# A change to a kernel

A Trainium2 kernel in raw Bass. Each change is traced through the code before it is run; then its result is given, and at the end why.

## The inputs

From the reference program:

~~~python
kernel_name = 'mk_adaln_ffn_d1_seqx_r8_1971d6'
~~~

The reference program's inputs, by name, type and shape:

~~~text
x: float32 [32, 128, 128]
fside_BxS_0: float32 [32, 128]
itok_BxSxS_0_4: int32 [32, 128, 128]
fside_BxSxS_0: float32 [32, 128, 128]
cond_2048: float32 [32, 256]
mask_BxS_ff1: float32 [32, 128]
mask_BxS_ff0: float32 [32, 128]
L0_cond_init_mem: float32 [1, 128]
L0_cond_w_qin: float32 [128, 128]
L0_cond_b_qin: float32 [128]
L0_cond_w_pl: float32 [128, 128]
L0_cond_b_pl: float32 [128]
L0_cond_w_pc: float32 [128, 128]
L0_cond_b_pc: float32 [128]
L0_cond_w_q: float32 [128, 384]
L0_cond_b_q: float32 [128]
L0_cond_w_k: float32 [128, 384]
L0_cond_b_k: float32 [128]
L0_cond_w_v: float32 [128, 384]
L0_cond_b_v: float32 [128]
L0_cond_w_pk: float32 [128, 128]
L0_cond_b_pk: float32 [128]
L0_cond_w_pv: float32 [128, 128]
L0_cond_b_pv: float32 [128]
L0_cond_w_mu: float32 [128, 256]
L0_cond_b_mu: float32 [128]
L0_cond_w_cb: float32 [128, 256]
L0_cond_b_cb: float32 [128]
L0_ffn_in_proj_w: float32 [384, 128]
L0_ffn_in_proj_b: float32 [384]
L0_ffn_out_proj_w: float32 [128, 128]
L0_ffn_out_proj_b: float32 [128]
L0_ffn_ln1_g: float32 [128]
L0_ffn_ln1_b: float32 [128]
L0_ffn_ln2_g: float32 [128]
L0_ffn_ln2_b: float32 [128]
L0_ffn_w_group: float32 [128, 4]
L0_ffn_b_group: float32 [4]
L0_ffn_w_expert: float32 [4, 128, 2]
L0_ffn_b_expert: float32 [4, 2]
L0_ffn_w1: float32 [8, 128, 256]
L0_ffn_b1: float32 [8, 256]
L0_ffn_w2: float32 [8, 256, 128]
L0_ffn_b2: float32 [8, 128]
~~~

## The kernel

This version passes the check below. Parts that the changes do not touch are left out, as marked.

~~~python
from contextlib import ExitStack
import numpy as np
import concourse.bass as bass
from concourse import mybir
F32 = mybir.dt.float32
BF16 = mybir.dt.bfloat16
I32 = mybir.dt.int32
ALU = mybir.AluOpType
ACT = mybir.ActivationFunctionType
AX_X = mybir.AxisListType.X
B, N, D = 32, 128, 128
TOK = B * N
GB = 4
G = B // GB
GT = GB * N
T_ITER = 4
TYPES = 4
ALPHA = 0.2
# ... lines 19 to 40 stand in the diff
STRIP = 32
# ... lines 42 to 54 stand in the diff
DUMMY = EXPERTS * REGION
# ... lines 56 to 93 stand in the diff
    with ExitStack() as ctx:
        def sb(name, shape, dt=F32):
            return ctx.enter_context(nc.sbuf_tensor(name, shape, dt))
        def sem(name):
            return ctx.enter_context(nc.semaphore(name))
        x_t = sb("x_t", [128, TOK])
        ctx_t = sb("ctx_t", [128, TOK])
        w = sb("w", [128, NW])
        cst = sb("cst", [128, NC])
        rowv = sb("rowv", [128, NR])
# ... lines 104 to 111 left out
        k_m, q_m = (room_v[:, at * TOK:(at + 1) * TOK].rearrange("p (a i n) -> p a i n", a=2, i=PER_R)
                    for at in range(2))
# ... lines 114 to 129 left out
        def Bf(*shape, dt=F32):
            return carve("b", shape, dt)
# ... lines 132 to 173 left out
        xc_s = Bf(128, 4, GT)
        v_a = Bf(128, 2, GB, VROW)
        nmp = Bf(128, 2, PER_R, N, dt=BF16)
        q_s = Bf(128, 2, GT)
        k_s = Bf(128, 2, GT)
        o_n = Bf(128, 2, D)
# ... lines 180 to 188 stand in the diff
        nm = sb("nm", [128, 2, HEADS])
# ... lines 190 to 192 left out
        stats = sb("stats", [128, GB, 6])
# ... lines 194 to 201 stand in the diff
        pick = sb("pick", [128, GB, 4])
# ... lines 203 to 238 left out
        row_i = sb("row_i", [128, SLOTS], I32)
# ... lines 240 to 246 stand in the diff
        ht_s = Cf(128, 2, FF)
# ... lines 248 to 257 left out
        ones_h = sb("ones_h", [128, 128], BF16)
        def W(name, c=0, n=D):
            a = WCOLS[name][0] + c * D
            return w[:, a:a + n]
        def bias(name):
            a = WCOLS["bias"][0] + BIAS[name]
            return w[:, a:a + 1]
        def C(name):
            a, b = CCOLS[name]
            return cst[:, a:b]
        def R(name):
            a, b = RCOLS[name]
            return rowv[:, a:b]
        def bank(name, shape, dt=F32):
            return ctx.enter_context(nc.psum_tensor(name, shape, dt))
        SC = bank("SC", [128, ROWS_R, GT])
        ST = bank("ST", [128, ROWS_R, GT])
        four = lambda ap: ap.rearrange("p (a n) -> p a n", a=4)
        T0, T1 = four(SC[:, 0, :]), four(SC[:, 1, :])
        V = SC[:, 2:4, :].rearrange("p r (a c) -> p (r a) c", c=256)
        PC, PT, M, U = ST[:, 0, :], four(ST[:, 1, :]), four(ST[:, 2, :]), ST[:, 3, :]
# ... lines 279 to 281 left out
        OT = SC[:, 0, :]
        OQ = SC[:, 1, :]
# ... lines 284 to 296 stand in the diff
         cv_ready, ckw2_ready, bkw2_ready, bqw1_ready, fold_mm, fold_ready, qfold_mm, kbias_mm,
# ... lines 298 to 312 left out
        def S(name):
            if name not in sems:
                sems[name] = sem(name)
            return sems[name]
        STEPS = T_ITER * G
        LEAD = 2
        FLOW = range(-LEAD, B + 1)
        def group(u, back):
            g, b = divmod(u, GB)
            return (g + back, b, 0 <= g + back < G)
        def batch(v):
# ... lines 324 to 333 stand in the diff
                for g in range(G):
# ... lines 335 to 350 left out
        def _(sp):
# ... lines 352 to 361 left out
            def load_rows(p):
                if p >= 2:
                    sp.wait_ge(S(f"scattered{p % 2}"), 16 * GB * (p // 2))
# ... lines 365 to 367 left out
                load_rows(p)
# ... lines 369 to 375 stand in the diff
            load_rows(6)
            def load_tile(k):
                at = sp.value_load(row_i[0:1, k:k + 1], min_val=0, max_val=DUMMY)
                if k >= RING:
                    sp.wait_ge(S("fin_ready"), k - RING + 1)
# ... lines 381 to 406 left out
        def _(pool):
# ... lines 408 to 430 left out
                pool.tensor_tensor(vx[:, bs, :], vx[:, bs, :], R("bv").unsqueeze(1).broadcast_to([128, GB, D]), ALU.add)\
# ... lines 432 to 451 left out
            for par in range(2):
                ones = v_a[:, par, :, 0:HEADS * VW].rearrange("p b (h c) -> p b h c", c=VW)[:, :, :, HD]
# ... lines 454 to 459 stand in the diff
                bc = lambda n: R(n).unsqueeze(1).broadcast_to([128, GB, D])
                row = rows[:, p % 2, :, :]
                pool.tensor_tensor(x1_g[:, :, :], xn[:, :, :], bc("ln1g"), ALU.mult).then_inc(S("x1g_ready"), 1)
                pool.wait_ge(S("x1g_ready"), p + 1)
                pool.wait_ge(S(f"in_rows{p % 2}"), 16 * (p // 2 + 1))
                pool.tensor_tensor(row[:, :, 0:D], x1_g[:, :, :], bc("ln1b"), ALU.add).then_inc(S("row_x1"), 1)
                pool.tensor_tensor(row[:, :, D:2 * D], row[:, :, D:2 * D], bc("ln2b"), ALU.add).then_inc(S("row_x1"), 1)
                pool.tensor_copy(row[:, :, 2 * D + 1:2 * D + 2].bitcast(I32),
                                 id_s[:, p * GB:(p + 1) * GB].unsqueeze(2)).then_inc(S("row_x1"), 1)
            def scatter(p):
                pool.wait_ge(S("route_chain"), (p + 1) * ROUTE)
                pool.wait_ge(S("row_x1"), 3 * (p + 1)).then_inc(S("passed"), 1)
                for b in range(GB):
                    pool.indirect_dma_start(sorted_rows, bass.IndirectOffsetOnAxis(ap=slot_i[:, p % 2, b:b + 1], axis=0),
                                            rows[:, p % 2, b, :], None, bounds_check=DUMMY - 1, oob_is_err=False)\
                        .then_inc(S(f"scattered{p % 2}"), 16)
# ... lines 476 to 481 left out
            def mask_queries(g):
                pool.wait_ge(S("query_ready"), g + 1)
                for i in (0, 1):
                    pool.tensor_tensor(q_m[:, g % 2, i, :], q_s[:, g % 2, :],
                                       C("hmask")[:, i:i + 1].broadcast_to([128, GT]), ALU.mult)\
                        .then_inc(S("qm_pool"), 1)
# ... lines 488 to 513 left out
            pool.wait_ge(S("va_zero"), 2)
# ... lines 515 to 521 stand in the diff
                    mask_keys(nxt, (0, 1, 2))
                if u == GB - 1:
                    pads()
# ... lines 525 to 548 stand in the diff
                t = k - 3
                if 0 <= t < SLOTS:
                    pool.wait_ge(S(f"in_tile{t % RING}"), turn_of(t, RING))
                    if t >= RING:
                        pool.wait_ge(S(f"sent{(t - RING) % 4}"), turn_of(t - RING, 4)).then_inc(S("passed"), 1)
# ... lines 554 to 563 left out
        def _(pe):
# ... lines 565 to 725 left out
            def cond(g, out):
                pe.matmul(out, W("cb", 0), x_t[:, g * GT:(g + 1) * GT], start=True, stop=False)
                pe.matmul(out, W("cb", 1), ctx_t[:, g * GT:(g + 1) * GT], start=False, stop=True)\
                    .then_inc(S("cond_mm"), 1)
# ... lines 730 to 735 left out
            def value(g, out):
                for b in range(GB):
                    mm = pe.matmul(out[:, b * N:(b + 1) * N], xc_s[:, g % 4, b * N:(b + 1) * N], W("wi", 2),
                                   start=True, stop=True)
                mm.then_inc(S("value_mm"), 1)
            def scores(v):
# ... lines 742 to 748 left out
                for r in range(ROWS_R):
                    at = slice(STRIP * r, STRIP * (r + 1))
                    mm = pe.matmul(SC[:, r, :], q_s[at, g % 2, b * N:(b + 1) * N],
                                   k_m[at, g % 2, :, b * N:(b + 1) * N], start=True, stop=True)
                    if r % 2:
                        mm.then_inc(S("s_mm"), 1)
            def turned_scores(v):
# ... lines 756 to 763 stand in the diff
                              q_m[at, g % 2, :, b * N:(b + 1) * N], start=True, stop=False)
                pe.wait_ge(S("mt_out"), v + 1)
                for r in range(ROWS_R):
                    at = slice(STRIP * r, STRIP * (r + 1))
                    mm = pe.matmul(ST[:, r, :], ones_h[at, :], rhs_m[at, v % 2, :], start=False, stop=True)
# ... lines 769 to 786 left out
            def turn_outputs(v):
                pe.wait_ge(S("o_out"), v + 1)
                for i in range(PER_R):
                    mm = pe.transpose(OQ[:, i * N:(i + 1) * N], o_raw[:, v % 2, i * N:(i + 1) * N], C("ident"))
                mm.then_inc(S("oq_mm"), 1)
            def turn_heads(v):
                pe.wait_ge(S("on_ready"), v + 1)
                pe.transpose(ON, o_n[:, v % 2, :], C("ident")).then_inc(S("on_mm"), 1)
# ... lines 795 to 813 stand in the diff
                          start=True, stop=False)
                for b in range(GB - 1):
                    later = GB - 1 - b
                    pe.matmul(Y1[:, (b + 1) * EXPERTS:GB * EXPERTS].rearrange("p (b e) -> p b e", b=later),
                              ones_h[:, :], oh_h[:, b, :].unsqueeze(1).broadcast_to([128, later, EXPERTS]),
                              start=False, stop=False)
                pe.matmul(Y1[:, 0:GB * EXPERTS].rearrange("p (b e) -> p b e", b=GB), ones_h[:, :],
                          cs_h[:, :].unsqueeze(1).broadcast_to([128, GB, EXPERTS]), start=False, stop=True)\
                    .then_inc(S("rank_mm"), 1)
# ... lines 823 to 833 left out
            def lower_banks_free(u):
# ... lines 835 to 840 left out
                if batch(u - 5):
                    pe.wait_ge(S("h_ready"), u - 4)
# ... lines 843 to 887 stand in the diff
            rounds(pe, step)
            pe.wait_ge(S("halves_ready"), 2)
            for u in FLOW:
# ... lines 891 to 901 left out
                if batch(u + LEAD):
# ... lines 903 to 908 stand in the diff
                    pe.wait_ge(S("tops_ready"), 2 * (u + LEAD + 1))
                if batch(u + 1):
# ... lines 911 to 919 stand in the diff
                for _ in range(n):
                    pe.matmul(four(bank), before_h[:, :], ones_h[:, :].unsqueeze(1).broadcast_to([128, 4, N]),
                              start=True, stop=True)
            def rest(k):
                if k == 0:
# ... lines 925 to 927 left out
# ... lines 928 to 955 stand in the diff
                t = k - 4
                if 0 <= t < SLOTS:
# ... lines 958 to 968 stand in the diff
                                       w2_s[:, bass.ds(e * FF + f * D, D)], start=False, stop=(f == 1))
                    mm.then_inc(S("y_mm"), 1)
                t = k - 2
                if 0 <= t < SLOTS:
                    if t == 0:
                        pe.wait_ge(S("ex_ready"), 2 * B - 1)
                    if t == 1:
# ... lines 976 to 982 stand in the diff
                        mm = pe.matmul(HT[t % 2][:, f * N:(f + 1) * N], w1_r[:, t % 4, f * 128:(f + 1) * 128],
                                       xt_s[:, t % 2, :], start=True, stop=True)
                    mm.then_inc(S("ht_mm"), 1)
# ... lines 986 to 994 left out
                    pe.transpose(XT[k % 2], tile_s[:, k % RING, 0:D], C("ident")).then_inc(S("xt_mm"), 1)
        @block.vector
        def _(dve):
# ... lines 998 to 1015 left out
            dve.tensor_copy(ident_h[:, :], C("ident")).then_inc(consts_ready, 1)
# ... lines 1017 to 1041 left out
            dve.tensor_scalar(ctx_t[:, :], mask_b[:, :], bias("init"), None, ALU.mult).then_inc(ctx_done, G)
# ... lines 1043 to 1088 left out
                    dve.tensor_scalar(t_rhs[:, i, :], sel_s[:, :], C("kmask")[:, i:i + 1], C("qind")[:, i:i + 1],
                                      ALU.mult, ALU.add)
                for b in range(GB // 2):
                    op = dve.tensor_scalar(t_lhs[:, b, :], sel_s[:, :], C("isq")[:, b:b + 1], C("isk")[:, b:b + 1],
                                           ALU.mult, ALU.add)
# ... lines 1094 to 1137 left out
            def step(t, g, front, ahead):
# ... lines 1139 to 1149 left out
                if ahead:
# ... lines 1151 to 1160 stand in the diff
                dst = v_a[:, g % 2, :, 0:HEADS * VW].rearrange("p b (h c) -> p b h c", c=VW)
# ... lines 1162 to 1174 left out
            def normalise(v):
# ... lines 1176 to 1184 left out
                dve.tensor_tensor(o_n[:, v % 2, :].rearrange("p (j i c) -> p j i c", j=ROWS_R, i=PER_R),
                                  o[:, :, :, 0:HD],
                                  rden[:, :].rearrange("p (j i) -> p j i", j=ROWS_R).unsqueeze(3)
                                  .broadcast_to([128, ROWS_R, PER_R, HD]), ALU.mult).then_inc(S("on_ready"), 1)
            def residual_out(v):
                g, b = divmod(v, GB)
# ... lines 1191 to 1201 stand in the diff
                    op = dve.bn_aggr(mv[:, b, :], stats[:, b, :])
# ... lines 1203 to 1217 stand in the diff
                for n in links:
# ... lines 1219 to 1227 stand in the diff
                        op = dve.tensor_tensor(dg[:, :, :], lg[:, :, 0:4], bc(gm[:, :], 4), ALU.subtract)
                    elif n == 3:
                        op = dve.scalar_tensor_tensor(pick[:, :, :], dg[:, :, :], 0.0, per_batch(C("pref"), 4),
                                                      ALU.is_equal, ALU.mult)
# ... lines 1232 to 1249 left out
                        op = dve.tensor_tensor(oh_h[:, :, :], per_batch(C("iota"), EXPERTS), bc(ev[:, :], EXPERTS),
                                               ALU.is_equal)
# ... lines 1252 to 1279 left out
            dve.tensor_copy(before_h[:, :], C("before")).then_inc(S("halves_ready"), 1)
            dve.tensor_copy(ones_h[:, :], C("ones")).then_inc(S("halves_ready"), 1)
# ... lines 1282 to 1326 left out
                then(dve.tensor_tensor(pad_at[:, :], cnt[:, :], C("base"), ALU.add))
                dve.tensor_copy(pad_i[:, :], pad_at[:, :]).then_inc(S("pads_known"), 1)
            def last_table():
                then(dve.tensor_tensor(full[:, :, :], C("start").unsqueeze(1).broadcast_to([128, EXPERTS, 32]),
                                       wide(cnt[:, :]), ALU.is_lt))
                then(dve.tensor_reduce(spare[:, :], full[:, :, :], AX_X, ALU.add))
# ... lines 1333 to 1408 stand in the diff
                last, fresh = k - LAST, k - 4
# ... lines 1410 to 1438 left out
        def _(act):
# ... lines 1440 to 1531 left out
            def query_out(g, src):
                act.wait_ge(S("query_mm"), g + 1)
                act.activation(q_s[:, g % 2, :], src, ACT.Identity, scale=float(HD) ** -0.5, bias=iq_s[:, :])\
                    .then_inc(S("query_ready"), 1)
            def key_out(g, src):
                act.wait_ge(S("key_mm"), g + 1)
# ... lines 1538 to 1545 stand in the diff
                for pair in range(2):
# ... lines 1547 to 1554 left out
            def tops_turned(v):
# ... lines 1556 to 1558 left out
                act.activation(rhs_m[:, v % 2, :], MT, ACT.Copy).then_inc(S("mt_out"), 1)
            def heads_turned(v):
                if v >= 2:
# ... lines 1562 to 1571 stand in the diff
                act.activation(ee[:, :], nd[:, :], ACT.Exp).then_inc(S("gate_exps"), 1)
            act.activation(iq_s[:, :], bias("iq"), ACT.Copy, scale=float(HD) ** -0.5).then_inc(S("iq_ready"), 1)
# ... lines 1574 to 1576 left out
            for u in FLOW:
# ... lines 1578 to 1590 stand in the diff
                    key_out(later, Y0)
                if batch(u - 1):
                    outputs_out(u - 1)
                if batch(u + 1):
# ... lines 1595 to 1617 stand in the diff
                        act.dma_start(sorted_rows[bass.ds(at, N), :], pad_row[:, :]).then_inc(S("padded"), 16)
            act.wait_ge(S("pad_ready"), 2)
            act.wait_ge(S("eps_ready"), 1)
            act.wait_ge(S("in_experts"), 48)
# ... lines 1622 to 1665 left out
def layouts(a):
# ... lines 1667 to 1669 left out
    def chunks(m):
        return m.reshape(m.shape[0], -1, 128).transpose(2, 1, 0).reshape(128, -1)
    cols = np.zeros((128, 24), np.float32)
# ... lines 1673 to 1690 stand in the diff
            "mask": np.ascontiguousarray(a["mask_BxS_ff1"].reshape(1, TOK)),
# ... lines 1692 to 1700 left out
~~~

## The check

Each version is built for the chip and then run in the instruction-level simulator with its race detector on. The run must end, and the outputs must be finite and agree with the reference within bounds. A version can fail by a data race, a semaphore race, a deadlock, NaN or inf, wrong values, a read of memory that it has not written, or a refusal by the build. The simulator fills memory that was never written with NaN and refuses most reads of bytes that still belong to an earlier tile.

## Change 1, to the kernel above

~~~diff
--- before.py
+++ after.py
@@ -19,22 +19,25 @@
 BIG = float(2.0 ** 53)
 NPART = 3
 QK = 2 * TYPES
+GROUPS_E, EXPERTS, FF = 4, 8, 256
+LOGITS = GROUPS_E + EXPERTS
 WCOLS = {}
 def _columns():
     at = 0
     for name, n in (("bias", 24), ("fside", B), ("qin", D), ("qt", T_ITER * D), ("pk", D), ("pv", D),
                     ("w1t", TYPES), ("w2t", TYPES), ("wk", 3 * D), ("wq", 3 * D), ("v", 3 * D), ("pl", D), ("pc", D),
-                    ("mu", 2 * D), ("cb", 2 * D), ("wi", 3 * D), ("wo", D), ("gate", D)):
+                    ("mu", 2 * D), ("cb", 2 * D), ("wi", 3 * D), ("wo", D), ("wog", LOGITS),
+                    ("gate", LOGITS), ("wow", D)):
         WCOLS[name] = (at, at + n)
         at += n
     return at
 NW = _columns()
 BIAS = {n: i for i, n in enumerate(("qin", "pl", "pc", "q", "k", "mu", "cb", "pk", "pv", "qt0", "qt1", "qt2",
-                                    "qt3", "init", "iq", "ik", "ln1g", "ln1b"))}
+                                    "qt3", "init", "iq", "ik", "ln1g", "ln1b", "bo"))}
 NW_FIRST = WCOLS["wk"][0]
-RCOLS = {"iv": (0, 128), "bo": (128, 256), "ln1g": (256, 384), "ln1b": (384, 512), "ln2g": (512, 640),
-         "ln2b": (640, 768), "gate": (768, 780), "bv": (780, 908)}
-NR = 908
+RCOLS = {"iv": (0, 128), "bo": (128, 256), "bog": (256, 268), "ln1g": (268, 396), "ln1b": (396, 524),
+         "ln2g": (524, 652), "ln2b": (652, 780), "gate": (780, 792), "bv": (792, 920)}
+NR = 920
 HEADS = 16
 HD = D // HEADS
 VW = HD + 1
@@ -42,13 +45,11 @@
 ROWS_R = D // STRIP
 PER_R = HEADS // ROWS_R
 VROW = 192
-EXPERTS, FF = 8, 256
-GROUPS_E = 4
 REGION = TOK + N
 ROW = 260
 TILES = TOK // N + EXPERTS - 1
 SLOTS = TILES
-COUNTED = 5
+COUNTED = 6
 FIRST = -((EXPERTS * (N - 1) - COUNTED * GT) // N)
 LATER = SLOTS - FIRST
 RING = 10
@@ -56,38 +57,45 @@
 W1ROW = FF + FF // 128
 FAR = 1 << 20
 EPS = 1e-5
-CCOLS = {"ident": (0, 128), "ones": (128, 256), "kmask": (256, 260), "qind": (260, 264), "isq": (264, 268),
-         "isk": (268, 272), "hmask": (272, 288), "pref": (288, 292), "iota": (292, 300), "base": (300, 308),
-         "half": (308, 312), "before": (312, 440), "start": (440, 472), "upto": (472, 536), "tile": (536, 576),
-         "regionT": (576, 584)}
-NC = 584
+CCOLS = {}
+def _constants():
+    at = 0
+    for name, n in (("ident", 128), ("gdir", LOGITS), ("ones", 128), ("kmask", 4), ("qind", 4), ("isq", 4), ("isk", 4),
+                    ("hmask", PER_R), ("pref", 4), ("iota", 8), ("base", 8), ("half", 4), ("before", 128),
+                    ("start", 32), ("upto", 64), ("tile", 40), ("less", NPART - 1)):
+        CCOLS[name] = (at, at + n)
+        at += n
+    return at
+NC = _constants()
 WORK = 17024
 def shape_constants():
     c = np.zeros((128, NC), np.float32)
-    c[:, 0:128] = np.eye(128)
-    c[:, 128:256] = 1.0
+    at = {n: c[:, a:b] for n, (a, b) in CCOLS.items()}
+    at["ident"][:] = np.eye(128)
+    at["ones"][:] = 1.0
     for row in range(128):
         b, r = divmod(row, 32)
         part, j = divmod(r, QK)
         if part >= NPART:
             continue
         if j < TYPES:
-            c[row, 260 + j] = 1.0
-            c[row, 264 + b] = 1.0
+            at["qind"][row, j] = 1.0
+            at["isq"][row, b] = 1.0
         else:
-            c[row, 256 + j - TYPES] = 1.0
-            c[row, 268 + b] = 1.0
+            at["kmask"][row, j - TYPES] = 1.0
+            at["isk"][row, b] = 1.0
     for p in range(128):
-        c[p, 272 + p // HD % PER_R] = 1.0
-    c[:, 288:292] = np.arange(GROUPS_E, 0, -1)
-    c[:, 292:300] = np.arange(EXPERTS) - EXPERTS
-    c[:, 300:308] = np.arange(EXPERTS) * REGION
-    c[:, 308:312] = -0.5
-    c[:, 312:440] = np.triu(np.ones((128, 128)), 1)
-    c[:, 440:472] = np.arange(32) * N
-    c[:, 472:536] = np.tril(np.ones((8, 8))).reshape(-1)
-    c[:, 536:576] = np.arange(40)
-    c[:, 576:584] = REGION
+        at["hmask"][p, p // HD % PER_R] = 1.0
+    at["pref"][:] = np.arange(GROUPS_E, 0, -1)
+    at["iota"][:] = np.arange(EXPERTS) - EXPERTS
+    at["base"][:] = np.arange(EXPERTS) * REGION
+    at["half"][:] = -0.5
+    at["before"][:] = np.triu(np.ones((128, 128)), 1)
+    at["start"][:] = np.arange(32) * N
+    at["upto"][:] = np.tril(np.ones((8, 8))).reshape(-1)
+    at["tile"][:] = np.arange(40)
+    for n in range(1, NPART):
+        at["less"][n:, n - 1] = -1.0
     return c
 def build(nc, x, xT, adj, mask, weights, rowvecs, consts, ids, w1, w2, b2, out):
     sorted_rows = nc.dram_tensor("sorted_rows", (DUMMY + N, ROW), F32, kind="Internal").ap()
@@ -180,9 +188,8 @@
         o_t = Bf(128, 2, N)
         rhs_m = Bf(128, 2, GT, dt=BF16)
         o_raw = Bf(128, 2, GT)
-        h_s = Bf(128, 2, GB, D)
+        h_s = Bf(128, 2, GB, D + LOGITS)
         xn = Bf(128, GB, D)
-        x1_t = Bf(128, GT)
         x1_g = Bf(128, GB, D)
         rows = Bf(128, 2, GB, ROW)
         pad_row = Bf(128, ROW)
@@ -194,8 +201,11 @@
         mv = sb("mv", [128, GB, 2])
         ve = sb("ve", [128, GB])
         rstd = sb("rstd", [128, GB])
+        shift1 = sb("shift1", [128, GB])
+        gsum = sb("gsum", [128, 2, LOGITS])
+        lgr = sb("lgr", [128, GB, LOGITS])
         id_s = sb("id_s", [128, B], I32)
-        lg = sb("lg", [128, GB, 12])
+        lg = sb("lg", [128, GB, LOGITS])
         gm = sb("gm", [128, GB])
         dg = sb("dg", [128, GB, 4])
         eg = sb("eg", [128, GB, 4])
@@ -240,7 +250,9 @@
         exp_i = sb("exp_i", [128, SLOTS], I32)
         pad_i = sb("pad_i", [128, EXPERTS], I32)
         w1_s, w2_s = x_t[:, 0:EXPERTS * W1ROW], ctx_t[:, 0:EXPERTS * FF]
-        b2_s = ctx_t[0:1, EXPERTS * FF:EXPERTS * (FF + D)]
+        b2_s = ctx_t[0:NPART, EXPERTS * FF:EXPERTS * (FF + D)]
+        b2_left = x_t[0:NPART, EXPERTS * W1ROW:EXPERTS * (W1ROW + D)]
+        b2_h = ctx_t[0:NPART, EXPERTS * (FF + D):EXPERTS * (FF + D) + EXPERTS * D // 2].bitcast(BF16)
         tile_s = Cf(128, RING, ROW)
         xt_s = Cf(128, 2, D)
         w1_r = Cf(128, 4, W1ROW)
@@ -284,13 +296,13 @@
         MT = SC[:, 2, 0:GT // 2].bitcast(BF16)
         ON = SC[:, 3, 0:N]
         Y0, Y1 = ST[:, 0, :], ST[:, 1, :]
-        HB = ST[:, 2, 0:N]
+        HB = ST[:, 2, 0:D + LOGITS]
         XT = [SC[:, 2, 0:D], SC[:, 1, 0:D]]
         HT = [ST[:, 0, 0:FF], SC[:, 0, 0:FF]]
         YB = [ST[:, 3, 0:D], SC[:, 3, 0:D]]
         HBANK = [ST[:, 0, :], SC[:, 0, :]]
-        TAILED = 10
-        Y2 = ST[:, 2, :]
+        def fillers(t):
+            return 10 if t == 0 else 3 if t < 12 or FIRST - 2 <= t < FIRST + 6 else 1
         in_w, in_w2, in_x, in_adj, in_mask, in_c, in_bv = (sem(n) for n in (
             "in_w", "in_w2", "in_x", "in_adj", "in_mask", "in_c", "in_bv"))
         (z_chain, cmd_mm, cmd_ready, ck_mm, cv_mm, ck_ready,
@@ -324,10 +336,8 @@
             return 0 <= v < B
         def turn_of(k, n):
             return 16 * (k // n + 1)
-        def gate_bank(p):
-            return Y2 if p == G - 1 else Y1
         ROUTE = 23
-        TOP_LINK, DIFF_LINK, HOT_LINK, RANK_LINK, SUM_LINK = 1, 11, 13, 16, 17
+        DIFF_LINK, HOT_LINK, RANK_LINK, SUM_LINK = 11, 13, 16, 17
         LAST = 6
         def rounds(eng, step):
             with eng.Fori(0, T_ITER - 1) as t:
@@ -369,7 +379,7 @@
             sp.wait_ge(S("cond_mm"), G)
             sp.dma_start(w1_s, w1).then_inc(S("in_experts"), 16)
             sp.dma_start(w2_s, w2).then_inc(S("in_experts"), 16)
-            sp.dma_start(b2_s, b2).then_inc(S("in_experts"), 16)
+            sp.dma_start(b2_s, b2.broadcast_to([NPART, EXPERTS * D])).then_inc(S("in_experts"), 16)
             load_rows(5)
             sp.wait_ge(S("pad_ready"), 2)
             sp.dma_start(sorted_rows[DUMMY:DUMMY + N, :], pad_row[:, :]).then_inc(S("padded"), 16)
@@ -454,6 +464,8 @@
                 pool.memset(ones, 1.0).then_inc(S("va_ones"), 1)
             def norm1_power(p):
                 pool.wait_ge(S("var_ready"), p + 1)
+                if p >= 1:
+                    pool.wait_ge(S("xn_ready"), p)
                 pool.tensor_tensor(rstd[:, :], ve[:, :], C("half"), ALU.pow).then_inc(S("rstd_ready"), 1)
             def rows_x1(p):
                 pool.wait_ge(S("xn_ready"), p + 1)
@@ -515,7 +527,6 @@
             for u in FLOW:
                 nxt, b, more = group(u, 1)
                 norm, _, normed = group(u, -2)
-                sent, _, ranked = group(u, -3)
                 if b == 0 and normed:
                     norm1_power(norm)
                 if b == 0 and more and nxt > 0:
@@ -525,24 +536,22 @@
                 if b == 1 and more and nxt > 0:
                     mask_keys(nxt, (3,))
                     mask_queries(nxt)
-                if b == 2 and ranked:
-                    scatter(sent)
+                if b == 2 and normed:
+                    rows_x1(norm)
                 if b == 3 and normed:
-                    rows_x1(norm)
+                    scatter(norm)
                 if batch(u + LEAD):
                     top_parts(u + LEAD)
             def rest(k):
                 if k == 0:
-                    scatter(G - 3)
+                    rows_x1(G - 2)
                 if k == 2:
                     norm1_power(G - 1)
                 if k == 3:
-                    rows_x1(G - 2)
+                    scatter(G - 2)
                 if k == 5:
-                    scatter(G - 2)
-                if k == 6:
                     rows_x1(G - 1)
-                if k == 10:
+                if k == 8:
                     scatter(G - 1)
             for k in range(SLOTS + LAST):
                 rest(k)
@@ -756,8 +765,7 @@
                 g, b = divmod(v, GB)
                 if b == 0:
                     pe.wait_ge(S("qm_pool"), 2 * (g + 1))
-                    pe.wait_ge(S("qm_dve"), g + 1)
-                    pe.wait_ge(S("qm_act"), g + 1)
+                    pe.wait_ge(S("qm_act"), 2 * (g + 1))
                 for r in range(ROWS_R):
                     at = slice(STRIP * r, STRIP * (r + 1))
                     pe.matmul(ST[:, r, :], k_s[at, g % 2, b * N:(b + 1) * N],
@@ -795,19 +803,18 @@
             def residual(v):
                 g, b = divmod(v, GB)
                 pe.wait_ge(S("ot_ready"), v + 1)
-                pe.matmul(HB, xc_s[:, g % 4, b * N:(b + 1) * N], C("ident"), start=True, stop=False)
-                pe.matmul(HB, o_t[:, v % 2, :], W("wo"), start=False, stop=True).then_inc(S("h_mm"), 1)
-            def turn_norm(p):
-                pe.wait_ge(S("xn_ready"), p + 1)
-                for b in range(GB):
-                    mm = pe.transpose(gate_bank(p)[:, b * N:(b + 1) * N], xn[:, b, :], C("ident"))
-                mm.then_inc(S("x1t_mm"), 1)
-            def gate(p):
-                pe.wait_ge(S("x1t_ready"), p + 1)
-                for b in range(GB):
-                    mm = pe.matmul(gate_bank(p)[:, b * N:b * N + 12], x1_t[:, b * N:(b + 1) * N], W("gate")[:, 0:12],
-                                   start=True, stop=True)
-                mm.then_inc(S("gate_mm"), 1)
+                pe.matmul(HB, xc_s[:, g % 4, b * N:(b + 1) * N], cst[:, 0:D + LOGITS], start=True, stop=False)
+                pe.matmul(HB, o_t[:, v % 2, :], W("wo", 0, D + LOGITS), start=False, stop=True).then_inc(S("h_mm"), 1)
+            def gate_sums():
+                pe.wait_ge(pt_evac, STEPS)
+                pe.wait_ge(S("gate_consts"), 2)
+                pe.matmul(Y1[:, 0:2 * LOGITS], C("ones"), gsum[:, :, :].rearrange("p a j -> p (a j)"),
+                          start=True, stop=True).then_inc(S("gate_mm"), 1)
+            def gate_folds():
+                pe.wait_ge(S("gate_consts"), 5)
+                pe.matmul(Y1[:, 0:LOGITS], W("wow"), C("gdir"), start=True, stop=True).then_inc(S("gate_mm"), 1)
+                pe.matmul(Y1[:, LOGITS:2 * LOGITS], C("ones"), gsum[:, 0, :], start=True, stop=True)\
+                    .then_inc(S("gate_mm"), 1)
             def rank(p):
                 pe.wait_ge(S("route_chain"), p * ROUTE + HOT_LINK)
                 pe.matmul(Y1[:, 0:GB * EXPERTS], before_h[:, :], oh_h[:, :, :].rearrange("p b e -> p (b e)"),
@@ -843,45 +850,36 @@
                 nxt, b, more = group(u - 1, 1)
                 later, _, far = group(u - 1, 2)
                 norm, _, normed = group(u - 1, -2)
-                sent, _, ranked = group(u - 1, -3)
-                if b == 0:
-                    if more:
-                        pe.wait_ge(S("query_ready"), nxt + 1)
-                    if ranked:
-                        pe.wait_ge(S("route_chain"), sent * ROUTE + RANK_LINK)
-                if b == 1:
-                    if more:
-                        pe.wait_ge(S("value_ready"), nxt + 1)
-                    if normed:
-                        pe.wait_ge(S("x1t_ready"), norm + 1)
+                if u in (0, 1):
+                    pe.wait_ge(S("gate_consts"), 5 if u == 0 else 7)
+                if b == 0 and more:
+                    pe.wait_ge(S("query_ready"), nxt + 1)
+                if b == 1 and more:
+                    pe.wait_ge(S("value_ready"), nxt + 1)
                 if b == 2:
                     if far:
                         pe.wait_ge(S("cond_ready"), later + 1)
                     if normed:
-                        pe.wait_ge(S("route_chain"), norm * ROUTE + TOP_LINK)
+                        pe.wait_ge(S("route_chain"), norm * ROUTE + RANK_LINK)
                 if b == 3 and far:
                     pe.wait_ge(S("key_ready"), later + 1)
             def pieces(u):
                 nxt, b, more = group(u, 1)
                 later, _, far = group(u, 2)
-                norm, _, normed = group(u, -2)
-                sent, _, ranked = group(u, -3)
                 if batch(u):
                     pe.wait_ge(S("ex_ready"), 2 * u + 1)
                 if b == 0 and more:
                     query(nxt, Y0)
-                if b == 1:
-                    if more:
-                        value(nxt, Y0)
-                    if normed:
-                        turn_norm(norm)
-                if b == 2:
-                    if normed:
-                        gate(norm)
-                    if far and later > 1:
-                        cond(later, Y0)
+                if b == 1 and more:
+                    value(nxt, Y0)
+                if b == 2 and far and later > 1:
+                    cond(later, Y0)
                 if b == 3 and far:
                     key(later, Y0)
+                if u == -1:
+                    gate_sums()
+                if u == 0:
+                    gate_folds()
             def count(out, p, signal):
                 pe.wait_ge(S("route_chain"), p * ROUTE + SUM_LINK)
                 pe.matmul(out, ones_h[:, :], cs_h[:, :], start=True, stop=True).then_inc(S(signal), 1)
@@ -903,6 +901,9 @@
                     pe.wait_ge(S("tops_ready"), 2 * (u + LEAD) + 1)
                 if batch(u - 1):
                     weigh(u - 1)
+                norm, b, normed = group(u, -2)
+                if b == 2 and normed:
+                    rank(norm)
                 if batch(u - 2):
                     turn_outputs(u - 2)
                 if batch(u + LEAD):
@@ -911,9 +912,6 @@
                     turn_tops(u + 1)
                 if batch(u - 3):
                     turn_heads(u - 3)
-                sent, b, ranked = group(u, -3)
-                if b == 0 and ranked:
-                    rank(sent)
                 if u == B - 1:
                     count(SC[:, 2, 0:EXPERTS], COUNTED - 1, "first_mm")
             def warm(bank, n):
@@ -928,28 +926,19 @@
                     turn_heads(B - 2)
                     pe.wait_ge(S("h_ready"), B - 3)
                     residual(B - 3)
-                    pe.wait_ge(S("route_chain"), (G - 3) * ROUTE + RANK_LINK)
-                    turn_norm(G - 2)
                 if k == 1:
                     pe.wait_ge(S("ot_ready"), B - 1)
                     turn_heads(B - 1)
                     pe.wait_ge(S("h_ready"), B - 2)
                     residual(B - 2)
-                    gate(G - 2)
+                    rank(G - 2)
                 if k == 2:
                     pe.wait_ge(S("h_ready"), B - 1)
                     residual(B - 1)
-                if k == 3:
-                    rank(G - 2)
-                if k == 4:
-                    pe.wait_ge(S("h_ready"), B)
-                    turn_norm(G - 1)
                 if k == 6:
-                    gate(G - 1)
-                if k == 8:
                     pe.wait_ge(S("route_chain"), (G - 2) * ROUTE + RANK_LINK)
                     rank(G - 1)
-                if k == 9:
+                if k == 7:
                     count(Y1[:, 0:EXPERTS], G - 1, "cnt_mm")
             for k in range(SLOTS + LAST - 1):
                 rest(k)
@@ -958,11 +947,12 @@
                     e = pe.value_load(exp_i[0:1, t:t + 1], min_val=0, max_val=EXPERTS - 1)
                     if t == 0:
                         pe.wait_ge(S("ex_ready"), 2 * B)
+                        pe.wait_ge(S("b2_parts"), 5)
                     if t == 1:
                         pe.wait_ge(S("ot_ready"), B)
                     if t >= 2:
                         pe.wait_ge(S("res_ready"), t - 1)
-                    pe.matmul(YB[t % 2], C("ones")[0:1, :], b2_s[:, bass.ds(e * D, D)], start=True, stop=False)
+                    pe.matmul(YB[t % 2], ones_h[0:NPART, :], b2_h[:, bass.ds(e * D, D)], start=True, stop=False)
                     pe.wait_ge(S("ht_ready"), t + 1)
                     for f in range(2):
                         mm = pe.matmul(YB[t % 2], ht_s[:, t % 2, f * N:(f + 1) * N],
@@ -976,7 +966,7 @@
                         pe.wait_ge(S("o_out"), B)
                     if t >= 2:
                         pe.wait_ge(S("ht_ready"), t - 1)
-                    warm(HBANK[t % 2], 10 if t in (0, TAILED) else 3 if t < TAILED else 1)
+                    warm(HBANK[t % 2], fillers(t))
                     pe.wait_ge(S("xt_ready"), t + 1)
                     pe.wait_ge(S("w1_ready"), t + 1)
                     for f in range(2):
@@ -1151,10 +1141,6 @@
                     score_operands(s + 2)
                 if not (isinstance(t, int) and s + 3 >= STEPS):
                     pl_times_pc(s + 3, (g + 3) % G)
-            def mask_queries(g):
-                dve.wait_ge(S("query_ready"), g + 1)
-                dve.tensor_scalar(q_m[:, g % 2, 2, :], q_s[:, g % 2, :], C("hmask")[:, 2:3], None, ALU.mult)\
-                    .then_inc(S("qm_dve"), 1)
             def value_out(g, src):
                 dve.wait_ge(S("value_mm"), g + 1)
                 dve.wait_ge(S("va_ones"), 2)
@@ -1191,11 +1177,12 @@
                 if b == 0 and g >= 2:
                     dve.wait_ge(S("xn_ready"), g - 1)
                 dve.wait_ge(S("h_mm"), v + 1)
-                dve.tensor_tensor(h_s[:, g % 2, b, :], HB, R("bo"), ALU.add).then_inc(S("h_ready"), 1)
+                dve.tensor_tensor(h_s[:, g % 2, b, :], HB, rowv[:, RCOLS["bo"][0]:RCOLS["bog"][1]], ALU.add)\
+                    .then_inc(S("h_ready"), 1)
             def norm1_stats(v):
                 g, b = divmod(v, GB)
                 dve.wait_ge(S("h_ready"), v + 1)
-                dve.bn_stats(stats[:, b, :], h_s[:, g % 2, b, :]).then_inc(S("stats_ready"), 1)
+                dve.bn_stats(stats[:, b, :], h_s[:, g % 2, b, 0:D]).then_inc(S("stats_ready"), 1)
             def norm1_variance(p):
                 dve.wait_ge(S("stats_ready"), GB * (p + 1))
                 for b in range(GB):
@@ -1203,15 +1190,48 @@
                 op.then_inc(S("mv_ready"), 1)
                 dve.wait_ge(S("mv_ready"), p + 1)
                 dve.tensor_scalar(ve[:, :], mv[:, :, 1], EPS, None, ALU.add).then_inc(S("var_ready"), 1)
-            def norm1_out(p):
+            def gate_weights():
+                dve.tensor_scalar(gsum[:, 0, :], W("gate", 0, LOGITS), bias("ln1g"), None, ALU.mult)\
+                    .then_inc(S("gate_consts"), 1)
+                dve.tensor_scalar(gsum[:, 1, :], W("gate", 0, LOGITS), bias("ln1b"), None, ALU.mult)\
+                    .then_inc(S("gate_consts"), 1)
+            def gate_centred():
+                dve.wait_ge(S("gate_mm"), 1)
+                dve.scalar_tensor_tensor(C("gdir"), Y1[:, 0:LOGITS], -1.0 / D, gsum[:, 0, :], ALU.mult, ALU.add)\
+                    .then_inc(S("gate_consts"), 1)
+                dve.tensor_tensor(R("gate"), R("gate"), Y1[:, LOGITS:2 * LOGITS], ALU.add)\
+                    .then_inc(S("gate_consts"), 1)
+                dve.wait_ge(S("gate_consts"), 3)
+                dve.tensor_scalar(gsum[:, 0, :], C("gdir"), bias("bo"), None, ALU.mult).then_inc(S("gate_consts"), 1)
+            def gate_folded():
+                dve.wait_ge(S("gate_mm"), 3)
+                dve.tensor_copy(W("wog", 0, LOGITS), Y1[:, 0:LOGITS]).then_inc(S("gate_consts"), 1)
+                dve.tensor_copy(R("bog"), Y1[:, LOGITS:2 * LOGITS]).then_inc(S("gate_consts"), 1)
+            def norm1_logits(p):
                 dve.wait_ge(S("rstd_ready"), p + 1)
                 if p >= 1:
-                    dve.wait_ge(S("x1t_mm"), p)
-                    dve.wait_ge(S("x1g_ready"), p)
-                for b in range(GB):
-                    op = dve.tensor_scalar(xn[:, b, :], h_s[:, p % 2, b, :], mv[:, b, 0:1], rstd[:, b:b + 1],
-                                           ALU.subtract, ALU.mult)
-                op.then_inc(S("xn_ready"), 1)
+                    dve.wait_ge(S("xn_ready"), p)
+                dve.scalar_tensor_tensor(shift1[:, :], mv[:, :, 0], -1.0, rstd[:, :], ALU.mult, ALU.mult)\
+                    .then_inc(S("shift1_ready"), 1)
+                dve.tensor_tensor(lgr[:, :, :], h_s[:, p % 2, :, D:D + LOGITS],
+                                  rstd[:, :].unsqueeze(2).broadcast_to([128, GB, LOGITS]), ALU.mult)\
+                    .then_inc(S("lgr_ready"), 1)
+            def bias_parts(n):
+                less = C("less")[0:NPART, :]
+                dve.wait_ge(S("in_experts"), 48)
+                if n:
+                    dve.wait_ge(S("b2_parts"), n)
+                if n == 0:
+                    op = dve.tensor_copy(b2_h, b2_s)
+                elif n == 2:
+                    op = dve.tensor_copy(b2_h, b2_left)
+                elif n == 1:
+                    op = dve.scalar_tensor_tensor(b2_left, b2_h, less[:, 0:1], b2_s, ALU.mult, ALU.add)
+                elif n == 3:
+                    op = dve.scalar_tensor_tensor(b2_left, b2_h, less[:, 1:2], b2_left, ALU.mult, ALU.add)
+                else:
+                    op = dve.tensor_copy(b2_h, b2_left)
+                op.then_inc(S("b2_parts"), 1)
             def route(p, links):
                 bc = lambda ap, n: ap.unsqueeze(2).broadcast_to([128, GB, n])
                 per_batch = lambda ap, n: ap.unsqueeze(1).broadcast_to([128, GB, n])
@@ -1219,9 +1239,8 @@
                     if n > 0:
                         dve.wait_ge(S("route_chain"), p * ROUTE + n)
                     if n == 0:
-                        dve.wait_ge(S("gate_mm"), p + 1)
-                        op = dve.tensor_tensor(lg[:, :, :], gate_bank(p).rearrange("p (b d) -> p b d", b=GB)[:, :, 0:12],
-                                               per_batch(R("gate"), 12), ALU.add)
+                        dve.wait_ge(S("lgr_ready"), p + 1)
+                        op = dve.tensor_tensor(lg[:, :, :], lgr[:, :, :], per_batch(R("gate"), LOGITS), ALU.add)
                     elif n == 1:
                         op = dve.tensor_reduce(gm[:, :], lg[:, :, 0:4], AX_X, ALU.max)
                     elif n == 2:
@@ -1333,76 +1352,76 @@
                 then(dve.tensor_tensor(nt[:, :], spare[:, :], taken[:, 0:EXPERTS], ALU.subtract))
                 then(dve.scalar_tensor_tensor(hop[:, :], nt[:, :], float(-N), turn[:, :], ALU.mult, ALU.add))
                 tile_rows(FIRST, LATER, t_base)
-            mask_queries(0)
+            gate_weights()
             dve.memset(eps_s[:, :], EPS).then_inc(S("eps_ready"), 1)
             for u in FLOW:
                 nxt, b, more = group(u, 1)
                 done, _, whole = group(u, -1)
                 norm, _, normed = group(u, -2)
-                sent, _, ranked = group(u, -3)
                 if batch(u + LEAD):
                     row_tops(u + LEAD)
-                if b == 2:
-                    if normed:
-                        route(norm, range(0, 1))
-                    if more and nxt > 0:
-                        mask_queries(nxt)
-                    if normed:
-                        route(norm, range(1, 6))
+                if u == -1:
+                    gate_centred()
+                if u == 0:
+                    gate_folded()
+                if b == 0 and normed:
+                    norm1_logits(norm)
+                    route(norm, range(0, 2))
+                if b == 2 and normed:
+                    route(norm, range(12, 15))
                 if batch(u - 4):
                     residual_out(u - 4)
                 if b == 1 and more and nxt > 0:
                     value_out(nxt, Y0)
+                if b == 2 and normed:
+                    route(norm, range(15, 17))
                 if batch(u - 2):
                     normalise(u - 2)
                 if batch(u - 4):
                     norm1_stats(u - 4)
+                if u == B - 2:
+                    for n in range(3):
+                        bias_parts(n)
                 if u == B - 1:
                     first_table()
-                if b == 0:
-                    if ranked:
-                        route(sent, range(15, 17))
-                    if normed:
-                        norm1_out(norm)
-                if b == 1 and ranked:
-                    route(sent, range(17, ROUTE))
+                if b == 0 and normed:
+                    route(norm, range(2, 7))
+                if b == 1 and normed:
+                    route(norm, range(7, 12))
                 if b == 2 and normed:
-                    route(norm, range(6, 9))
-                if b == 3:
-                    if whole:
-                        norm1_variance(done)
-                    if normed:
-                        route(norm, range(9, 15))
+                    route(norm, range(17, ROUTE))
+                if b == 3 and whole:
+                    norm1_variance(done)
             def rest(k):
                 if k == 0:
                     residual_out(B - 3)
                     normalise(B - 1)
                     norm1_stats(B - 3)
-                    route(G - 3, range(17, ROUTE))
+                    route(G - 2, range(7, 13))
                 if k == 1:
                     residual_out(B - 2)
                     norm1_stats(B - 2)
-                    route(G - 2, range(0, 6))
+                    route(G - 2, range(13, 17))
                 if k == 2:
                     residual_out(B - 1)
                     norm1_stats(B - 1)
                     norm1_variance(G - 1)
-                    route(G - 2, range(6, 13))
+                    bias_parts(3)
+                    bias_parts(4)
+                    route(G - 2, range(17, ROUTE))
                 if k == 3:
-                    norm1_out(G - 1)
-                    route(G - 2, range(13, 17))
+                    norm1_logits(G - 1)
+                    route(G - 1, range(0, 3))
                 if k == 4:
-                    route(G - 2, range(17, ROUTE))
+                    route(G - 1, range(3, 8))
+                if k == 5:
+                    route(G - 1, range(8, 13))
                 if k == 6:
-                    route(G - 1, range(0, 6))
+                    route(G - 1, range(13, 17))
                 if k == 7:
-                    route(G - 1, range(6, 13))
-                if k == 8:
-                    route(G - 1, range(13, 17))
-                if k == 9:
                     last_pads()
                     route(G - 1, range(17, ROUTE))
-                if k == 10:
+                if k == 8:
                     last_table()
             for k in range(SLOTS + LAST):
                 rest(k)
@@ -1538,8 +1557,9 @@
                 act.activation(k_s[:, g % 2, :], src, ACT.Identity, bias=bias("ik")).then_inc(S("key_ready"), 1)
             def mask_queries(g):
                 act.wait_ge(S("query_ready"), g + 1)
-                act.activation(q_m[:, g % 2, 3, :], q_s[:, g % 2, :], ACT.Copy, scale=C("hmask")[:, 3:4])\
-                    .then_inc(S("qm_act"), 1)
+                for i in (2, 3):
+                    act.activation(q_m[:, g % 2, i, :], q_s[:, g % 2, :], ACT.Copy, scale=C("hmask")[:, i:i + 1])\
+                        .then_inc(S("qm_act"), 1)
             def exponentials(v):
                 if v >= 2:
                     act.wait_ge(S("o_mm"), v - 1)
@@ -1562,10 +1582,14 @@
                     act.wait_ge(S("h_mm"), v - 1)
                 act.wait_ge(S("on_mm"), v + 1)
                 act.activation(o_t[:, v % 2, :], ON, ACT.Copy).then_inc(S("ot_ready"), 1)
-            def norm1_turned(p):
-                act.wait_ge(S("x1t_mm"), p + 1)
-                act.activation(x1_t[:, :], gate_bank(p), ACT.Identity, scale=bias("ln1g"), bias=bias("ln1b"))\
-                    .then_inc(S("x1t_ready"), 1)
+            def norm1_out(p):
+                act.wait_ge(S("shift1_ready"), p + 1)
+                if p >= 1:
+                    act.wait_ge(S("x1g_ready"), p)
+                for b in range(GB):
+                    op = act.activation(xn[:, b, :], h_s[:, p % 2, b, 0:D], ACT.Identity, scale=rstd[:, b:b + 1],
+                                        bias=shift1[:, b:b + 1])
+                op.then_inc(S("xn_ready"), 1)
             def gate_exps(p):
                 act.wait_ge(S("route_chain"), p * ROUTE + DIFF_LINK)
                 act.activation(eg[:, :, :], dg[:, :, :], ACT.Exp).then_inc(S("gate_exps"), 1)
@@ -1578,13 +1602,10 @@
                 nxt, b, more = group(u, 1)
                 later, _, far = group(u, 2)
                 norm, _, normed = group(u, -2)
-                sent, _, ranked = group(u, -3)
                 if batch(u):
                     exponentials(u)
                 if b == 0 and more and nxt > 0:
                     query_out(nxt, Y0)
-                if b == 1 and normed:
-                    norm1_turned(norm)
                 if b == 2 and far and later > 1:
                     cond_out(later, Y0)
                 if b == 3 and far and later > 0:
@@ -1595,23 +1616,25 @@
                     tops_turned(u + 1)
                 if batch(u - 3):
                     heads_turned(u - 3)
-                if b == 0 and ranked:
-                    gate_exps(sent)
-                if b == 1 and more and nxt > 0:
-                    mask_queries(nxt)
+                if b == 1 and normed:
+                    norm1_out(norm)
+                if b == 2:
+                    if normed:
+                        gate_exps(norm)
+                    if more and nxt > 0:
+                        mask_queries(nxt)
             def rest(k):
                 if k == 0:
                     heads_turned(B - 2)
-                    norm1_turned(G - 2)
+                    norm1_out(G - 2)
                 if k == 1:
                     heads_turned(B - 1)
-                if k == 3:
                     gate_exps(G - 2)
-                if k == 5:
-                    norm1_turned(G - 1)
+                if k == 4:
+                    norm1_out(G - 1)
+                if k == 6:
+                    gate_exps(G - 1)
                 if k == 8:
-                    gate_exps(G - 1)
-                if k == 10:
                     act.wait_ge(S("pads_known"), 1)
                     for e in range(EXPERTS // 2, EXPERTS):
                         at = act.value_load(pad_i[0:1, e:e + 1], min_val=e * REGION, max_val=e * REGION + TOK)
@@ -1673,18 +1696,19 @@
     for n, v in (("qin", c["b_qin"]), ("pl", c["b_pl"]), ("pc", c["b_pc"]), ("q", c["b_q"]), ("k", c["b_k"]),
                  ("mu", c["b_mu"]), ("cb", c["b_cb"]), ("pk", c["b_pk"]), ("pv", c["b_pv"]), ("qt0", bqt[0]),
                  ("qt1", bqt[1]), ("qt2", bqt[2]), ("qt3", bqt[3]), ("init", c["init_mem"][0]),
-                 ("iq", f["in_proj_b"][:D]), ("ik", f["in_proj_b"][D:2 * D]), ("ln1g", f["ln1_g"]),
+                 ("iq", f["in_proj_b"][:D]), ("ik", f["in_proj_b"][D:2 * D]), ("bo", f["out_proj_b"]), ("ln1g", f["ln1_g"]),
                  ("ln1b", f["ln1_b"])):
         cols[:, BIAS[n]] = v
-    gates = np.zeros((128, D), np.float32)
+    gates = np.zeros((128, LOGITS), np.float32)
     gates[:, 0:GROUPS_E] = f["w_group"]
     gates[:, GROUPS_E:GROUPS_E + EXPERTS] = f["w_expert"].transpose(1, 0, 2).reshape(D, EXPERTS)
     pieces = {"qin": c["w_qin"].T, "pk": c["w_pk"].T, "pv": c["w_pv"].T,
               "qt": qt[:T_ITER].transpose(2, 0, 1).reshape(128, -1), "wq": c["w_q"], "wk": c["w_k"],
               "fside": a["fside_BxS_0"].T, "w1t": wes[:TYPES, :D].T, "w2t": wes[:TYPES, D:].T,
               "pl": c["w_pl"].T, "pc": c["w_pc"].T, "v": chunks(c["w_v"]), "mu": chunks(c["w_mu"]),
-              "cb": chunks(c["w_cb"]), "wi": f["in_proj_w"].T, "wo": f["out_proj_w"].T, "gate": gates, "bias": cols}
-    rowvecs = np.concatenate([f["in_proj_b"][2 * D:], f["out_proj_b"], f["ln1_g"], f["ln1_b"], f["ln2_g"],
+              "cb": chunks(c["w_cb"]), "wi": f["in_proj_w"].T, "wo": f["out_proj_w"].T, "wog": np.zeros((128, LOGITS), np.float32),
+              "gate": gates, "wow": f["out_proj_w"], "bias": cols}
+    rowvecs = np.concatenate([f["in_proj_b"][2 * D:], f["out_proj_b"], np.zeros(LOGITS, np.float32), f["ln1_g"], f["ln1_b"], f["ln2_g"],
                               f["ln2_b"], f["b_group"], f["b_expert"].reshape(-1), c["b_v"]]).reshape(1, NR)
     return {"xT": np.ascontiguousarray(a["x"].transpose(2, 0, 1).reshape(128, TOK)),
             "adj": np.ascontiguousarray(a["itok_BxSxS_0_4"].transpose(1, 0, 2).reshape(128, TOK)),
~~~

### Trace

1. Diff, hunk by hunk.
 - Columns: `wog` goes after `wo`, `gate` shrinks to 12, `wow` is added; `bog` goes after `bo`; `NR` is 920; `COUNTED` is 6.
 - Constants: `_constants()` puts `gdir` after `ident` and adds `less`; `hmask` is 4 wide and `regionT` is gone.
 - Buffers: `h_s` is 140 wide, `x1_t` is dropped; `shift1`, `gsum`, `lgr`, `b2_left` and `b2_h` are new.
 - Banks: `HB` is 140 columns; gate sums use `Y1`; `Y2` and `gate_bank` are gone.
 - SP: `b2` is broadcast to 3 partitions.
 - Pool: `rows_x1` and `scatter` move earlier; `norm1_power` gains a wait.
 - PE: `turn_norm` and `gate` go; `gate_sums` and `gate_folds` arrive; `rank` moves to b == 2; the bias matmul becomes bf16 with K = 3.
 - DVE: query masking goes; logits come from `h_s`; the `route` ranges move; `bias_parts` is added.
 - ACT: masks 2 and 3, `norm1_out`, and earlier `gate_exps`.

2. Is the algebra right? `gsum` holds gate·ln1g and gate·ln1b, and the ones matmul gives column sums on every partition. `gdir` is G' − sum/D, so h@gdir equals (h−mean)@G'. `W("wow").T @ gdir` gives [in, e], which is Wo^T·gdir for `wog`. `gsum[:,0]=gdir*bo` is summed into `bog`. `lgr` multiplies by rstd and `R("gate")` carries the ln1b term. `W("wo", 0, 140)`, `cst[:, 0:140]` and `rowv[128:268]` each cover two adjacent fields. The values agree with the former logits up to fp32 rounding.

3. Do the new shapes fit? `HB` is 560 bytes of a 2 KiB bank. `b2_left` is x_t 2064..3088, and `b2_h` is ctx_t 3072..3584 viewed as 1024 bf16; both tensors have 4096 columns. The b carve loses 512 columns and gains 96. `hmask` needs only PER_R = 4 columns, and the printed reads use i up to 3. Whether an omitted line still names `regionT` or `x1_t` is not visible.

4. `gate_consts`, by value: `gate_weights` 2; `gate_sums` waits for 2 and raises `gate_mm` to 1; `gate_centred` gives 3 and 4, waits for 3 before reading `gdir`, then gives 5. `gate_folds` waits for 5 and raises `gate_mm` to 3; `gate_folded` waits for 3 and gives 7. Every increment of `gate_consts` is DVE's, and the Trainium skill's page on PSUM says that queue is strict FIFO. PE raises `gate_mm` alone, in order. Nothing foreign can meet a wait.

5. Could `Y1` be overwritten early? `gate_sums` runs at u = −1 after `pe.wait_ge(pt_evac, STEPS)`, and PT is that bank. Whether an omitted setup piece also used it is unseen. At u = 0, `pieces` waits for `ex_ready` 1 before `gate_folds`; `lower_banks_free` then waits for 5 at u = 0 and 7 at u = 1. `residual(0)` comes after 7, so `gdir` and `wog` are written. `bog` on DVE is ordered through `h_mm`, whose PE chain passed 7.

6. Does `rank` at b == 2 find `Y1` free? `pieces(u)` is not among the printed lines after the `tops_ready` wait, so it lies in the omitted stretch before it, and it contains `pe.wait_ge(S("ex_ready"), 2 * u + 1)`. The next turned scores wait for `norm * ROUTE + RANK_LINK`, which is link 15 done. At k = 1, ex_ready 63 was already waited in `pieces(31)`.

7. Deadlock between `rank`, `route` and `gate_exps`? `rank(p)` needs links 0..12; DVE issues 12..14 at the head of b == 2. Does a link below 15 wait for `gate_exps`? If one did, ACT's call, after `tops_turned(u+1)`, would need PE's `turn_tops`, which follows `rank`. The waits of those links are partly omitted. However, the old order ran 9..14 at b == 3 while ACT's `gate_exps` came in the next iteration after `tops_turned`, which needs the next `row_tops` on DVE. A wait below 15 would already have stopped that passing version, so these links have none.

8. Links 15 and 16 now precede `normalise(u-2)` on DVE. PE puts `rank` ahead of `turn_outputs(u-2)`, and what PE does before it needs `row_tops(u+2)` and `residual_out`, both earlier on DVE. Even a `gate_exps` wait here would resolve, since ACT before it depends on `normalise(u-3)` only. Links 17.. come last on DVE, after ACT's exponent call can proceed from links ≤ 10, done at b == 1.

9. The tail: for group 6, links 7..12 at k = 0, `rank` and `gate_exps` at k = 1, 13..16 at k = 1, 17.. at k = 2. For group 7: 8..12 at k = 5, rank and exps at k = 6, 17.. at k = 7. The old lags (k = 7, 8, 9) are the same. `count` at k = 7 waits for 7·23+17, reached at k = 6; `last_pads` at k = 7 consumes it.

10. `xn`, `rstd` and `shift1`. ACT `norm1_out(p)` waits for `shift1_ready` p+1 and `x1g_ready` p. `shift1` is rewritten after `xn_ready` p. `rstd` has two readers: ACT is closed by Pool's new `xn_ready` wait. Is DVE's `lgr` read closed? `var_ready` p+1 comes from `norm1_variance(p)`, later on DVE than link 0 of p−1, which waited for `lgr_ready`. Both readers are covered. `h_s` reuse waits for `xn_ready` g−1, and the `lgr` read of it is closed by DVE's own wait for `lgr_ready` at link 0, which comes before the overwrite.

11. `bias_parts`. Row 0 keeps h; rows 1 and 2 become b2−h, then row 2 subtracts its second rounding: parts h, m, l. Each step waits for `b2_parts` n, and PE waits for 5. The first wait is `in_experts` 48 at u = 30; the three DMAs sum to exactly 48, so only full completion meets it. SP issues them after `cond_mm` G, last raised at u = 22, so x_t and ctx_t are no longer being read by `cond`. `less` is a [3,1] pointer scalar from partition 0, the same quadrant as the tensors.

12. Query masks: ACT adds 2 per group and PE waits `2 * (g + 1)`. ACT writes at b == 2, before the next group's turned scores. The call for group 0 on ACT lies in omitted lines.

13. `COUNTED` 6: 6·512−1016 = 2056, so `FIRST` is 17 and `LATER` 22. `count` for group 5 at u = 31 needs link 16, done at u = 30. `cs_h` is next changed by group 6 link 16, behind `rank(6)`, which PE issues after the count. `scatter(5)` is now at u = 31. SP's waits before the first tiles are omitted.

14. Pool `scatter` at b == 3 waits for links finished at b == 2, and `rows_x1` at b == 2 waits for ACT's b == 1 work. Neither waits on a later `top_parts`.

15. No printed line yields a fault. The riskiest new access is `rank` writing `Y1` at b == 2, closed by the `ex_ready` wait in `pieces` and the moved `RANK_LINK` wait. Remaining doubt lies in the omitted setup use of `Y1`, the early read of `R("gate")`, and SP's tile waits. The forecast is a pass.

Verdict before the run: it passes the check (chance of passing: 77 in 100).

### Result

The version passed the check. It also gave the right result on a Trainium2 chip.

## Why change 1 passed

A near version failed with a data race:

~~~text
PsumBankConflict: PSUM bank conflict (core 0): PE WRITE(ST) and the earlier DVE READ(ST) both use PSUM bank 5, partitions 0-31, and nothing orders them: the earlier instruction is DVE instruction #863 and engine PE is only synchronized with DVE instructions through #861.
Prior Instruction I-7696 : DVE TensorTensor out=[dt.float32@rowv_set+780:[[920, 128], [1, 12]]] in=[dt.float32@rowv_set+780:[[920, 128], [1, 12]], dt.float32@ST_set+524:[[2048, 128], [1, 12]]] op=AluOpType.add  update:S[gate_consts]++1
[cut]
~~~

From that version to this one:

~~~diff
--- before.py
+++ after.py
@@ -851,6 +851,6 @@
                 later, _, far = group(u - 1, 2)
                 norm, _, normed = group(u - 1, -2)
-                if u == 1:
-                    pe.wait_ge(S("gate_consts"), 7)
+                if u in (0, 1):
+                    pe.wait_ge(S("gate_consts"), 5 if u == 0 else 7)
                 if b == 0 and more:
                     pe.wait_ge(S("query_ready"), nxt + 1)
~~~

The tightest place is the reuse of `Y1`, which is `ST[:, 1, :]`. `gate_sums` writes it at u = -1 and `gate_centred` reads it back on DVE. The second read, `dve.tensor_tensor(R("gate"), R("gate"), Y1[:, LOGITS:2 * LOGITS], ALU.add)`, makes the fourth `gate_consts` increment.

The line that holds is `pe.wait_ge(S("gate_consts"), 5 if u == 0 else 7)`. Five increments cannot have arrived until both reads of `Y1` have completed.

The near version waited only at u == 1, for 7. Its message names DVE #863, reading `ST_set+524` (512 + 12, so `Y1` from column 12) with `gate_consts`++1, against a PE write to bank 5, with PE synchronized only through #861. The cut message does not name the PE instruction. It is likely the r = 1 score matmul into `ST[:, r, :]` in `turned_scores`, issued before `gate_folds` reaches its own wait for 5; the call site is left out.

The rule comes from the message and from the Trainium skill's page on PSUM: a PE write and a DVE read of one bank and quadrant must be ordered. The simulator and the chip run passed this version; the near version on a chip is not run.

The trace in hindsight. The forecast was right. Step 5 touched the deciding line but misplaced it: "`pieces` waits for `ex_ready` 1 before `gate_folds`; `lower_banks_free` then waits for 5 at u = 0". The near version's race shows a bank 5 write that nothing orders after the `R("gate")` read, so the wait for 5 must act before `gate_folds`' own wait for 5; after it, it would add nothing.

Step 15 ranked `rank` writing `Y1` as riskiest; the run with that one wait removed points to the `gate_sums` readback.

Recounted and standing: 2064..3088, 3072..3584, 2056, 17, 22, the route ranges. Step 6 placed `pieces` by inference; steps 7, 12 and 13 leaned on left-out lines. The pass settles setup use of `Y1`, the `R("gate")` read and SP's tile waits for the checker.

To carry over. When a change borrows a PSUM bank for one extra matmul inside a running pipeline, find the next PE write to that bank and check that it waits for a semaphore count covering every readback, not only the first or a later round's.
